# A change to a kernel

A Trainium2 kernel in raw Bass. Each change is traced through the code before it is run; then its result is given, and at the end why.

## The inputs

From the reference program:

~~~python
kernel_name = 'mk_seq_preln_d1_jaxref_r2_0b256b'
~~~

The reference program's inputs, by name, type and shape:

~~~text
L0_attn_x: float32 [8, 2048, 512]
L0_attn_A_log: float32 [512, 16]
L0_attn_D: float32 [512]
L0_attn_x_proj_w: float32 [96, 512]
L0_attn_dt_proj_w: float32 [512, 64]
L0_attn_dt_proj_b: float32 [512]
L0_ffn_weight_q: int8 [512, 512]
L0_ffn_weight_scale: float32 [512]
L0_ffn_bias: float32 [512]
~~~

## The kernel

This version passes the check below. Parts that the changes do not touch are left out, as marked.

~~~python
import concourse.bass as bass
from concourse import mybir
from contextlib import ExitStack
PERIOD = 1000
PLACES = {
        "act_b": (-254, -225, -223, -180, -180, -169, -139, -106, -105, -62, -29, 24, 33, 33, 72, 72, 108,
        108, 146, 157, 241, 241, 241, 241, 252, 361, 367, 382, 382, 385, 401, 518, 554, 554, 554, 555, 564,
        565, 582, 590, 675, 700),
        "add_b": (1370,),
        "add_c": (2141,),
        "aggr0": (-1134,),
        "amax": (1155,),
        "ascale": (1263,),
        "b_c": (-452,),
        "bc_out": (-478,),
        "bias_p": (20000, 20001, 20002, 20003),
        "carry": (32, 51, 110, 154, 208, 294, 329, 354, 528, 560, 594, 645, 663, 754, 829, 932),
        "centre": (1370, 1370, 1371, 1380),
        "d_t": (-442, -407, -375, -369),
        "decay": (-186, -185, -149, -113, -61, -58, -33, -7, -6, 30, 37, 37, 37, 37, 62, 62, 62, 109, 129,
        139, 142, 142, 142, 142, 180, 197, 197, 197, 222, 222, 222, 280, 280, 284, 299, 303, 347, 347, 414,
        470, 472, 509, 515, 515, 520, 530, 530, 537, 600, 633, 635, 635, 662, 662, 662, 662, 662, 662, 662,
# ... lines 23 to 79 left out
FIRST = {
# ... lines 81 to 152 left out
LAST = {
# ... lines 154 to 196 left out
def build(nc, cs, dg, b4, x, a_log, d_skip, wxp, wdt, dt_b, wq, ws, bias, out):
# ... lines 198 to 202 left out
    ALU = mybir.AluOpType
    ACT = mybir.ActivationFunctionType
    B, LB, D, NS = x.shape[0], 2048, 512, 16
    L = 512
    T = L // 128
    KB = D // 128
    NCH = B * LB // L
    CPB = LB // L
    END = NCH - 1
    MAGIC = 12582912.0
    NX = 4
    ROWS = {2: 4, 5: 4, 8: 4, 11: 4, 14: 4, 15: 2}
    DIAG = tuple(ROWS)
    SCALED = tuple(n for n in range(NS) if ROWS.get(n, 0) < T)
    BYACT = tuple((n, j) for n in SCALED for j in range(ROWS.get(n, 0), T))
    NPB = 3
    NXP = 1
    NXA = T - NXP
    NB, NDG = len(SCALED), len(DIAG)
    W = NDG * T * 128
    NA, ND, NG, NR = 7, 3, 2, 4
    xf = x.rearrange("b l d -> (b l) d")
    of = out.rearrange("b l d -> (b l) d")
    AX = mybir.AxisListType
    ctx = ExitStack()
    with ctx:
        def sb(name, shape, dt=fp32):
            return ctx.enter_context(nc.sbuf_tensor(name, shape, dt))
        def ps(name, shape, dt=fp32):
            return ctx.enter_context(nc.psum_tensor(name, shape, dt))
        def sem(name):
            return ctx.enter_context(nc.semaphore(name))
        X = [sb(f"X{i}", [128, T, D]) for i in range(NX)]
        XN = [sb(f"XN{i}", [128, T, D]) for i in range(2)]
        DEL = [sb(f"DEL{i}", [128, KB, L]) for i in range(2)]
        CB = sb("CB", [128, 4 * NG, L])
        XT = sb("XT", [128, KB, L])
        XP = sb("XP", [97, L])
        BC = [sb(f"BC{i}", [128, T, NS]) for i in range(2)]
        A = [sb(f"A{i}", [128, KB, L]) for i in range(NA)]
        DB = [sb(f"DB{i}", [128, T, D]) for i in range(ND)]
        DG = sb("DG", [128, NR, T, 128])
        CAR = sb("CAR", [128, NS, KB])
        C = sb("C", [128, T, D])
        QT = sb("QT", [128, T, KB, 128], bf16)
        ST = sb("ST", [128, T, 6])
        MV = sb("MV", [128, T, 2])
        SX = sb("SX", [128, 3, T])
        SM = sb("SM", [128, 4, T])
        PW = sb("PW", [128, 4, T])
        RO = sb("RO", [128, 4, T])
        AM = sb("AM", [128, 4, T])
        ones = sb("ones", [128, 128])
        eps = sb("eps", [128, 2])
        idf = sb("idf", [128, 128])
        wqb = sb("wqb", [128, KB, D], bf16)
        wxs = sb("wxs", [128, KB, 96])
        wds = sb("wds", [97, D])
        al = sb("al", [128, KB, NS])
        ae = sb("ae", [128, KB, NS])
        an = sb("an", [128, KB, NS])
        dd = sb("dd", [128, KB, 128])
        dks = sb("dks", [128, KB])
        wsb = sb("wsb", [128, D])
        bib = sb("bib", [128, D])
        one = sb("one", [1, 128], bf16)
        big = sb("big", [1, D], bf16)
        CQ = C[:, 0:T // 2, :].rearrange("p t d -> p (t d)").bitcast(int16)
        CT = C[:, T // 2:T, :].rearrange("p t d -> p (t d)").bitcast(int16).rearrange("p (b r) -> p b r", r=128)
        PB = [ps(f"PB{i}", [128, L]) for i in range(NPB)]
        Y = [ps(f"Y{i}", [128, D]) for i in range(T)]
        PM = ps("PM", [128, 512])
        s_w = sem("s_w")
        s_w2 = sem("s_w2")
        s_w3 = sem("s_w3")
        s_xl = [sem(f"s_xl{i}") for i in range(NX)]
        s_x0 = [sem(f"s_x0{j}") for j in range(T)]
        s_id = sem("s_id")
        s_one = sem("s_one")
        s_zero = sem("s_zero")
        s_zd = [sem(f"s_zd{i}") for i in range(2)]
        s_ae = sem("s_ae")
        s_an = sem("s_an")
        s_wb = sem("s_wb")
        s_db = sem("s_db")
        s_car = sem("s_car")
        s_mul = sem("s_mul")
        s_mg = sem("s_mg")
        s_cs = sem("s_cs")
        s_cb = [sem(f"s_cb{i}") for i in range(NG)]
        s_dgs = sem("s_dgs")
        s_dgl = [sem(f"s_dgl{i}") for i in range(NR)]
        s_dd = sem("s_dd")
        s_dy = sem("s_dy")
        s_y = sem("s_y")
        s_exp = sem("s_exp")
        s_tb = sem("s_tb")
        s_th = sem("s_th")
        s_scan = sem("s_scan")
        s_bn = sem("s_bn")
        s_ag = sem("s_ag")
        s_nm = sem("s_nm")
        s_sq = sem("s_sq")
        s_rs = sem("s_rs")
        s_sh = sem("s_sh")
        s_lv = sem("s_lv")
        s_st = sem("s_st")
        s_xn = sem("s_xn")
        s_xnp = sem("s_xnp")
        s_xt = sem("s_xt")
        s_xe = sem("s_xe")
        s_xd = sem("s_xd")
        s_xp = sem("s_xp")
        s_xpe = sem("s_xpe")
        s_bct = sem("s_bct")
        s_bce = sem("s_bce")
        s_dt = sem("s_dt")
        s_del = sem("s_del")
        s_dlt = sem("s_dlt")
        s_du = sem("s_du")
        s_c = sem("s_c")
        s_cl = sem("s_cl")
        s_am = sem("s_am")
        s_la = sem("s_la")
        s_ro = sem("s_ro")
        s_ir = sem("s_ir")
        s_qu = sem("s_qu")
        s_as = sem("s_as")
        s_k = sem("s_k")
        s_pv = sem("s_pv")
        s_z = sem("s_z")
        s_zm = sem("s_zm")
        s_ep = sem("s_ep")
        s_big = sem("s_big")
        s_qt = sem("s_qt")
        s_tr = sem("s_tr")
        s_qe = sem("s_qe")
        s_mm = sem("s_mm")
        s_o = sem("s_o")
        s_xb = sem("s_xb")
        s_fp = sem("s_fp")
        s_fv = sem("s_fv")
        s_end = sem("s_end")
        s_oa = sem("s_oa")
        s_op = sem("s_op")
        s_b4 = sem("s_b4")
        s_xo = [sem(f"s_xo{i}") for i in range(2)]
        s_ab = [sem(f"s_ab{i}") for i in range(2)]
        s_ac = [sem(f"s_ac{i}") for i in range(2)]
        block = ctx.enter_context(nc.Block())
        def bank(p, i):
            return PM if p else Y[i]
        def bank_q(p, j):
            return PM if p < END else Y[j]
        def place(name, i, p):
            if p == 0 and i < len(FIRST.get(name, ())):
                return FIRST[name][i]
            if p == END and name in LAST:
                return PERIOD * p + LAST[name][i]
            return PERIOD * p + PLACES[name][i]
        def run(**tasks):
            for _, name, i, p in sorted((place(name, i, p), name, i, p) for name in tasks
                                        for i in range(len(PLACES[name])) for p in range(NCH)):
                tasks[name](p, i)
        def car_done(s):
            full, k = divmod(s + 1, NS)
            return (full - full // CPB) * NS + (k if full % CPB != CPB - 1 else 0)
        def scaled(s):
            full, k = divmod(s + 1, NS)
            return full * NB + len([n for n in SCALED if n < k])
        def loaded(p):
            return 16 * (p // NX + (1 if p % NX else 0))
        def rows(p):
            return XN[(p + 1) % 2] if p == END else C
        def diag_unit(e):
            return NS * (e // NDG) + DIAG[e % NDG]
        def scaled_unit(m):
            return NS * (m // NB) + SCALED[m % NB]
        @block.sync
        def _(sp):
            def load(p):
                i = p % NX
                if p >= NX:
                    sp.wait_ge(s_xo[(p - NX) % 2], 16 * ((p - NX) // 2 + 1))
                    sp.wait_ge(s_c, T * (p - NX + 1))
                sp.dma_start(X[i][:, :, :], xf[p * L:(p + 1) * L, :].rearrange("(t p) d -> p t d", p=128))\
                  .then_inc(s_xl[i], 16)
            def later(p):
                if p >= 2:
                    load(p)
            def store_c(p):
                sp.wait_ge(s_xpe, p + 1)
                if p >= 2:
                    for q in range(4 * p - 4 - NG, 4 * p - 4):
                        sp.wait_ge(s_cb[q % NG], 16 * (q // NG + 1))
                sp.dma_start(cs[p % 2], XP[80:96, :]).then_inc(s_cs, 16)
            def load_c(p, q):
                sp.wait_ge(s_cs, 16 * (p + 1))
                i = 4 * p + q
                if i >= NG:
                    sp.wait_ge(s_mul, 4 * (i - NG) + 4)
                sp.dma_start(CB[:, 4 * (i % NG):4 * (i % NG) + 4, :],
                             cs[p % 2, 4 * q:4 * q + 4, :].partition_broadcast(128)).then_inc(s_cb[i % NG], 16)
            def store_g(p):
                sp.wait_ge(s_bce, p + 1)
                if p <= 1:
                    sp.wait_ge(s_zd[p], 16)
                if p >= 2:
                    for e in range(NDG * (p - 2), NDG * (p - 1)):
                        sp.wait_ge(s_dgl[e % NR], 16 * (e // NR + 1))
                diagonals = dg[p % 2, 0:128 * (W + 1)].rearrange("(p w) -> p w", w=W + 1)[:, 0:W]\
                    .rearrange("p (n j c) -> p n j c", n=NDG, c=128)
                for d, n in enumerate(DIAG):
                    sp.dma_start(diagonals[:, d, :, 0], BC[p % 2][:, :, n], allow_slow_non_contiguous=True)\
                      .then_inc(s_dgs, 16)
            def load_g(p, d):
                e = NDG * p + d
                sp.wait_ge(s_dgs, 16 * NDG * (p + 1))
                if e >= NR:
                    sp.wait_ge(s_tb, 4 * diag_unit(e - NR) + 4)
                elif e == NR - 1:
                    sp.wait_ge(s_zd[1], 16)
                sp.dma_start(DG[:, e % NR, :, :],
                             dg[p % 2, 0:128 * W].rearrange("(p n j c) -> p n j c", p=128, n=NDG, c=128)[:, d, :, :])\
                  .then_inc(s_dgl[e % NR], 16)
            def put_x(p):
                if p == END:
                    return
                sp.wait_ge(s_y, T * (p + 1))
                sp.dma_start(of[p * L:(p + 1) * L, :].rearrange("(t p) d -> p t d", p=128), X[p % NX][:, :, :])\
                  .then_inc(s_xo[p % 2], 16)
            def turn(p):
                if p == END:
                    return
                sp.wait_ge(s_c, T * (p + 1))
                sp.dma_start_transpose(CT, CQ).then_inc(s_tr, 16)
            def blank(i, r):
                sp.dma_start(dg[i, 0:128 * W].rearrange("(p n w) -> p n w", p=128, n=NDG),
                             DG[:, r, :, :].rearrange("p j c -> p (j c)").unsqueeze(1).broadcast_to([128, NDG, T * 128]))\
                  .then_inc(s_zd[i], 16)
# ... lines 443 to 452 left out
            def late(p, i):
                if p:
                    return
                if i == 1:
                    blank(1, NR - 1)
# ... lines 458 to 467 left out
            def put_last(p, j):
                if p == END:
                    sp.wait_ge(s_fp if j < 2 else s_fv, j % 2 + 1)
                    sp.dma_start(of[p * L + j * 128:p * L + (j + 1) * 128, :], rows(p)[:, j, :]).then_inc(s_end, 16)
            run(put_last=put_last, late=late, turn=lambda p, i: turn(p), load=lambda p, i: later(p), store_c=lambda p, i: store_c(p), load_c=load_c,
                store_g=lambda p, i: store_g(p), load_g=load_g, put_x=lambda p, i: put_x(p))
# ... lines 474 to 480 left out
        def _(gp):
# ... lines 482 to 493 left out
            gp.wait_ge(s_one, 1)
            gp.affine_select(out=idf[:, :], in_=ones[:, :], compare_op=ALU.is_equal, fill=0.0,
                             base=0, pattern=[[-1, 128]], channel_multiplier=1).then_inc(s_id, 1)
            def shift0(p):
                gp.wait_ge(s_rs, p + 1)
                if p >= 1:
                    gp.wait_ge(s_xn, NXA * p)
                gp.tensor_tensor(SM[:, 3, :], SM[:, 2, :], SM[:, 1, :], ALU.mult).then_inc(s_sh, 1)
            def xn_p(p, i):
                j = NXA + i
                if i == 0:
                    gp.wait_ge(s_sh, p + 1)
                    if p >= 2:
                        gp.wait_ge(s_tb, 4 * NS * (p - 1))
                gp.tensor_scalar(XN[p % 2][:, j, :], X[p % NX][:, j, :], SM[:, 2, j:j + 1], SM[:, 3, j:j + 1],
                                 ALU.mult, ALU.add).then_inc(s_xnp, 1)
                if p == 0 and i == NXP - 1:
                    skip()
            def skip():
                gp.wait_ge(s_ae, 1)
                gp.tensor_scalar(an[:, :, :], ae[:, :, :], -1.0, 1.0, ALU.mult, ALU.mult).then_inc(s_an, 1)
                gp.wait_ge(s_id, 1)
                gp.wait_ge(s_w, 80)
                for g in range(KB):
                    gp.tensor_scalar(dd[:, g, :], idf[:, :], dks[:, g:g + 1], 1.0, ALU.mult, ALU.mult).then_inc(s_dd, 1)
            def ascale(p):
                if p >= 1:
                    gp.wait_ge(s_st, p)
                gp.wait_ge(s_ir, p + 1)
                gp.tensor_tensor(PW[:, 3, :], PW[:, 1, :], RO[:, 3, :], ALU.mult).then_inc(s_qu, 1)
                gp.wait_ge(s_qu, p + 1)
                gp.tensor_tensor(RO[:, 1, :], PW[:, 3, :], RO[:, 2, :], ALU.add).then_inc(s_as, 1)
                gp.wait_ge(s_as, p + 1)
                gp.wait_ge(s_pv, p + 1)
                gp.tensor_tensor(AM[:, 0, :], RO[:, 0, :], RO[:, 1, :], ALU.mult).then_inc(s_z, 1)
                gp.wait_ge(s_z, p + 1)
                if p >= 1:
                    gp.wait_ge(s_oa, T * p)
                gp.tensor_scalar(AM[:, 1, :], AM[:, 0, :], 2e-6 * D, 1.0 / (254.0 * D), ALU.max, ALU.mult).then_inc(s_zm, 1)
            def step(p):
                if p == END:
                    gp.wait_ge(s_st, p)
                gp.wait_ge(s_k, p + 1)
                gp.tensor_tensor(AM[:, 3, :], AM[:, 2, :], RO[:, 0, :], ALU.mult).then_inc(s_st, 1)
            def times_c(k, n):
                s = NS * k + n
                if s == NS * NCH - 1:
                    gp.wait_ge(s_cb[s // 4 % NG], 16 * (s // 4 // NG + 1))
                    for g in range(KB):
                        gp.wait_ge(s_scan, 4 * s + g + 1)
                        gp.tensor_tensor(A[s % NA][:, g, :], A[s % NA][:, g, :], CB[:, s % (4 * NG), :],
                                         ALU.mult).then_inc(s_mg, 1)
                    return
                if k % CPB != CPB - 1:
                    gp.wait_ge(s_car, car_done(s))
                else:
                    gp.wait_ge(s_scan, 4 * (s + 1))
                gp.wait_ge(s_cb[s // 4 % NG], 16 * (s // 4 // NG + 1))
                gp.tensor_tensor(A[s % NA][:, :, :], A[s % NA][:, :, :],
                                 CB[:, s % (4 * NG), :].unsqueeze(1).broadcast_to([128, KB, L]), ALU.mult).then_inc(s_mul, 1)
            def centre(p, j):
                if p == END:
                    return
                if j == 0:
                    gp.wait_ge(s_st, p + 1)
                    gp.wait_ge(s_nm, p + 1)
                gp.tensor_scalar(CQ[:, j * D:(j + 1) * D], X[p % NX][:, j, :], SX[:, 1, j:j + 1], AM[:, 3, j:j + 1],
                                 ALU.add, ALU.mult).then_inc(s_c, 1)
            def scale_p(p):
                if p == END:
                    return
                gp.wait_ge(s_oa, T * (p + 1))
                gp.wait_ge(s_w3, 32)
                gp.tensor_tensor(C[:, :, :], C[:, :, :], wsb[:, :].unsqueeze(1).broadcast_to([128, T, D]), ALU.mult)\
                  .then_inc(s_op, 1)
            def add_b(p):
                if p == END:
                    return
                if p == 0:
                    gp.wait_ge(s_b4, 16)
                gp.wait_ge(s_xo[p % 2], 16 * (p // 2 + 1))
                gp.dma_start(of[p * L:(p + 1) * L, :].rearrange("(p t) d -> p (t d)", p=128),
                             b4.rearrange("t d -> (t d)").partition_broadcast(128), accum_op=ALU.add).then_inc(s_ab[p % 2], 16)
            def add_c(p):
                if p == END:
                    return
                gp.wait_ge(s_op, p + 1)
                gp.wait_ge(s_ab[p % 2], 16 * (p // 2 + 1))
                gp.dma_start(of[p * L:(p + 1) * L, :].rearrange("(t p) d -> p t d", p=128), C[:, :, :],
                             accum_op=ALU.add).then_inc(s_ac[p % 2], 16)
            def bias_p(p, j):
                if p == END:
                    gp.wait_ge(s_cl, T)
                    gp.wait_ge(s_w3, 32)
                    gp.tensor_tensor(X[p % NX][:, j, :], X[p % NX][:, j, :], bib[:, :], ALU.add).then_inc(s_xb, 1)
            def last_p(p, j):
                if p == END:
                    gp.wait_ge(s_o, j + 1)
                    gp.wait_ge(s_xb, j + 1)
                    gp.tensor_tensor(rows(p)[:, j, :], rows(p)[:, j, :], X[p % NX][:, j, :], ALU.add).then_inc(s_fp, 1)
            run(bias_p=bias_p, last_p=last_p, shift0=lambda p, i: shift0(p), xn_p=xn_p, ascale=lambda p, i: ascale(p), step=lambda p, i: step(p), centre=centre,
                times_c=times_c, scale_p=lambda p, i: scale_p(p), add_b=lambda p, i: add_b(p), add_c=lambda p, i: add_c(p))
        @block.scalar
        def _(act):
            act.preload_act_table_set("natural_log_exp_and_others")
            def decay(k, i):
                n, g = divmod(i, KB)
                s = NS * k + n
                if n == 0:
                    act.wait_ge(s_del, KB * k + g + 1)
                    if k == 0:
                        act.wait_ge(s_an, 1)
                if g == 0 and s >= NA:
                    act.wait_ge(s_th, 4 * (s - NA + 1))
                act.activation(A[s % NA][:, g, :], DEL[k % 2][:, g, :], ACT.Exp, scale=an[:, g, n:n + 1])\
                   .then_inc(s_exp, 1)
            def carry(k, n):
                s = NS * k + n
                if k % CPB != CPB - 1:
                    act.wait_ge(s_scan, 4 * (s + 1))
                    act.activation(CAR[:, n, :], A[s % NA][:, :, L - 1], ACT.Copy).then_inc(s_car, 1)
            def act_b(k, i):
                n, j = BYACT[i]
# ... lines 617 to 621 left out
                if j == ROWS.get(n, 0):
                    if m >= ND:
                        act.wait_ge(s_tb, 4 * scaled_unit(m - ND) + 4)
                i = act.activation(DB[m % ND][:, j, :], XN[k % 2][:, j, :], ACT.Copy, scale=BC[k % 2][:, j, n:n + 1])
                if j == T - 1:
                    i.then_inc(s_db, 1)
            def log0(p):
                act.wait_ge(s_ag, T * (p + 1))
                if p == 0:
                    act.wait_ge(s_one, 3)
                else:
                    act.wait_ge(s_sh, p)
                act.activation(SM[:, 0, :], MV[:, :, 1], ACT.Ln, bias=eps[:, 0:1]).then_inc(s_ep, 1)
                act.activation(SM[:, 1, :], MV[:, :, 0], ACT.Copy, scale=-1.0).then_inc(s_ep, 1)
            def rstd0(p):
                act.wait_ge(s_ep, 2 * p + 2)
                if p >= 1:
                    act.wait_ge(s_xn, NXA * p)
                    act.wait_ge(s_xnp, NXP * p)
                act.activation(SM[:, 2, :], SM[:, 0, :], ACT.Exp, scale=-0.5).then_inc(s_rs, 1)
            def square(p, j):
                act.wait_ge(s_y, T * p + j + 1)
                if j == 0:
                    act.wait_ge(s_wb, 2)
                    if p == END:
                        act.wait_ge(s_tb, 4 * NS * p)
                    elif p >= 1:
                        act.wait_ge(s_ac[(p - 1) % 2], 16 * ((p - 1) // 2 + 1))
                        act.wait_ge(s_pv, p)
                act.activation(rows(p)[:, j, :], X[p % NX][:, j, :], ACT.Square, bias=SX[:, 0, j:j + 1], scale=-float(D),
                               accum_out=SX[:, 2, j:j + 1]).then_inc(s_sq, 1)
            def var1(p):
                act.wait_ge(s_sq, T * (p + 1))
                if p >= 1:
                    act.wait_ge(s_c, T * p)
                    act.wait_ge(s_st, p)
                act.activation(PW[:, 0, :], SX[:, 2, :], ACT.Ln, bias=eps[:, 0:1], scale=1.0 / D ** 3).then_inc(s_lv, 1)
                act.activation(SX[:, 1, :], SX[:, 0, :], ACT.Copy, scale=-1.0 / D).then_inc(s_nm, 1)
                act.wait_ge(s_lv, p + 1)
                act.activation(RO[:, 0, :], PW[:, 0, :], ACT.Exp, scale=-0.5).then_inc(s_pv, 1)
            def root(p):
                act.wait_ge(s_am, p + (T if p == END else 1))
                if p >= 1:
                    act.wait_ge(s_as, p)
                act.activation(PW[:, 2, :], PW[:, 1, :], ACT.Ln, bias=eps[:, 1:2]).then_inc(s_la, 1)
                act.wait_ge(s_la, p + 1)
                act.activation(RO[:, 2, :], PW[:, 2, :], ACT.Exp, scale=0.5).then_inc(s_ro, 1)
            def xn(p, j):
                if j == 0:
                    act.wait_ge(s_sh, p + 1)
                    if p >= 2:
                        act.wait_ge(s_tb, 4 * NS * (p - 1))
                act.activation(XN[p % 2][:, j, :], X[p % NX][:, j, :], ACT.Identity, bias=SM[:, 3, j:j + 1],
                               scale=SM[:, 2, j:j + 1]).then_inc(s_xn, 1)
                if p == 0 and j == NXA - 1:
                    act.wait_ge(s_w, 80)
                    act.activation(ae[:, :, :], al[:, :, :], ACT.Exp).then_inc(s_ae, 1)
            def xt_out(p, g):
                n = KB * p + g
                if p > 0 or g % 2 == 0:
                    act.wait_ge(s_xt, n + 1)
                    if g == 0 and p >= 1:
                        act.wait_ge(s_dy, T * p)
                    act.activation(XT[:, g, :], bank(p, g)[:, :], ACT.Copy).then_inc(s_xe, 1)
                if p == 0 and g == KB - 1:
                    act.preload_act_table_set("softplus")
            def xp_out(p):
                act.wait_ge(s_xp, p + 1)
                if p >= 1:
                    act.wait_ge(s_dt, KB * p)
                    act.wait_ge(s_cs, 16 * p)
                act.activation(XP[0:96, :], PM[0:96, :], ACT.Copy).then_inc(s_xpe, 1)
            def bc_out(p):
                act.wait_ge(s_bct, p + 1)
                if p >= 2:
                    act.wait_ge(s_dgs, 16 * NDG * (p - 1))
                act.activation(BC[p % 2][:, :, :], PM[:, :].rearrange("p (t e) -> p t e", t=T)[:, :, 64:80],
                               ACT.Copy).then_inc(s_bce, 1)
            def delta(p, g):
                act.wait_ge(s_dt, KB * p + g + 1)
                if g == 0 and p >= 2:
                    act.wait_ge(s_exp, 4 * NS * (p - 1))
                    act.wait_ge(s_dlt, T * (p - 1))
                act.activation(DEL[p % 2][:, g, :], bank(p, g)[:, :], ACT.Softplus).then_inc(s_del, 1)
                if g == KB - 1:
                    act.preload_act_table_set("natural_log_exp_and_others")
            def scale_a(p, j):
                if p == END:
                    return
                act.wait_ge(s_mm, T * p + j + 1)
                act.wait_ge(s_k, p + 1)
                act.activation(C[:, j, :], bank_q(p, j)[:, :], ACT.Copy, scale=AM[:, 1, j:j + 1]).then_inc(s_oa, 1)
            def qt_out(p, j):
                if p == END:
                    act.wait_ge(s_qt, j + 1)
                    if j == 0:
                        act.wait_ge(s_mm, T * p)
                    act.activation(QT[:, j, :, :].rearrange("p k l -> p (k l)"), Y[j][:, :], ACT.Copy,
                                   bias=-MAGIC).then_inc(s_qe, 1)
                elif j == 0:
                    act.wait_ge(s_tr, 16 * (p + 1))
                    if p >= 1:
                        act.wait_ge(s_mm, T * p)
                    act.activation(QT[:, :, :, :].rearrange("p t k l -> p (t k l)"), CT.rearrange("p b r -> p (b r)"), ACT.Copy)\
                       .then_inc(s_qe, 1)
            run(xn=xn, square=square, log0=lambda p, i: log0(p), rstd0=lambda p, i: rstd0(p), var1=lambda p, i: var1(p), root=lambda p, i: root(p),
                xt_out=xt_out, delta=delta,
                xp_out=lambda p, i: xp_out(p), bc_out=lambda p, i: bc_out(p),
                qt_out=qt_out, scale_a=scale_a, decay=decay, act_b=act_b,
                carry=carry)
        @block.tensor
        def _(pe):
            pe.wait_ge(s_id, 1)
            for i in range(40):
                pe.transpose(PM[:, 0:128], idf[:, :], idf[:, :])
            def tb(k, i):
                n, g = divmod(i, KB)
                s = NS * k + n
                if g == 0:
                    if n in DIAG:
                        pe.wait_ge(s_du, T * (k + 1))
                        e = NDG * k + DIAG.index(n)
                        pe.wait_ge(s_dgl[e % NR], 16 * (e // NR + 1))
                    if n in SCALED:
                        pe.wait_ge(s_db, scaled(s))
                u = 4 * s + g
                if u >= NPB:
                    pe.wait_ge(s_scan, u - NPB + 1)
                for j in range(T):
                    if j < ROWS.get(n, 0):
                        i = pe.matmul(PB[u % NPB][:, j * 128:(j + 1) * 128], XN[k % 2][:, j, g * 128:(g + 1) * 128],
                                      DG[:, (NDG * k + DIAG.index(n)) % NR, j, :], start=True, stop=True)
                    else:
                        i = pe.transpose(PB[u % NPB][:, j * 128:(j + 1) * 128],
                                         DB[(scaled(s) - 1) % ND][:, j, g * 128:(g + 1) * 128], idf[:, :])
                i.then_inc(s_tb, 1)
            def th(k, i):
                n, j = divmod(i, T)
                s = NS * k + n
                if j == 0:
                    if s == NS * NCH - 1:
                        pe.wait_ge(s_mg, KB)
                    else:
                        pe.wait_ge(s_mul, s + 1)
                if n == 0:
                    if k >= 1:
                        pe.wait_ge(s_y, T * (k - 1) + j + 1)
                    else:
                        pe.wait_ge(s_dd, KB)
                    for g in range(KB):
                        i = pe.matmul(Y[j][:, g * 128:(g + 1) * 128], XT[:, g, j * 128:(j + 1) * 128], dd[:, g, :],
                                      start=(g == 0), stop=False, skip_group_check=True)
                    i.then_inc(s_dy, 1)
                for g in range(KB):
                    i = pe.matmul(Y[j][:, g * 128:(g + 1) * 128], A[s % NA][:, g, j * 128:(j + 1) * 128], idf[:, :],
                                  is_transpose=True, start=False, stop=(n == NS - 1), skip_group_check=True)
                i.then_inc(s_th, 1)
            def idle(p, i):
                if p == END:
                    if i == 0:
                        pe.wait_ge(s_y, T * NCH)
                        pe.wait_ge(s_oa, T * END)
                    elif i == 1:
                        pe.wait_ge(s_sq, T * NCH)
                    elif i == 2:
                        pe.wait_ge(s_as, NCH)
                    else:
                        pe.wait_ge(s_k, NCH)
                    for _ in range((16, 22, 12, 6)[i]):
                        pe.transpose(PM[:, 0:128], idf[:, :], idf[:, :])
            def warm(p, i):
                if p == 0:
                    if i == 0:
                        pe.wait_ge(s_bce, 1)
                    for _ in range(8):
                        pe.transpose(PM[:, 0:128], idf[:, :], idf[:, :])
            def x_t(p, g):
                if g == 0:
                    pe.wait_ge(s_xn, NXA * (p + 1))
                    pe.wait_ge(s_xnp, NXP * (p + 1))
                    if p >= 1:
                        pe.wait_ge(s_du, T * p)
                    if p >= 3:
                        pe.wait_ge(s_oa, T * (p - 2))
                elif p:
                    pe.wait_ge(s_xe, KB * p + g - 2)
                for j in range(T):
                    i = pe.transpose(bank(p, g)[:, j * 128:(j + 1) * 128], XN[p % 2][:, j, g * 128:(g + 1) * 128],
                                     idf[:, :])
                i.then_inc(s_xt, 1)
            def x_p(p, g):
                if p == 0:
                    pe.wait_ge(s_xd if g % 2 else s_xe, g // 2 + 1)
                    pe.wait_ge(s_w, 80)
                elif g == 0:
                    pe.wait_ge(s_xe, KB * (p + 1) - 2)
                i = pe.matmul(PM[0:96, :], wxs[:, g, :], XT[:, g, :], start=(g == 0), stop=(g == KB - 1))
                if g == KB - 1:
                    i.then_inc(s_xp, 1)
            def b_c(p):
                pe.wait_ge(s_xpe, p + 1)
                for j in range(T):
                    i = pe.transpose(PM[:, j * 128:j * 128 + 96], XP[0:96, j * 128:(j + 1) * 128], idf[0:96, 0:96])
                i.then_inc(s_bct, 1)
            def d_t(p, g):
                if g == 0:
                    if p == 0:
                        pe.wait_ge(s_xpe, 1)
                        pe.wait_ge(s_one, 5)
                    else:
                        pe.wait_ge(s_bce, p + 1)
                elif p:
                    pe.wait_ge(s_del, KB * p + g)
                pe.matmul(bank(p, g)[:, :], wds[:, g * 128:(g + 1) * 128], XP[:, :], start=True, stop=True)\
                  .then_inc(s_dt, 1)
            def dl_t(p, j):
                if j == 0:
                    pe.wait_ge(s_del, KB * (p + 1))
                elif p:
                    pe.wait_ge(s_du, T * p + j)
                for g in range(KB):
                    i = pe.transpose(bank(p, j)[:, g * 128:(g + 1) * 128], DEL[p % 2][:, g, j * 128:(j + 1) * 128],
                                     idf[:, :])
                i.then_inc(s_dlt, 1)
            def q_t(p, j):
                if p < END:
                    return
                pe.wait_ge(s_cl, j + 1)
                if j == 0:
                    pe.wait_ge(s_big, 2)
                    pe.wait_ge(s_du, T * NCH)
                    pe.wait_ge(s_oa, T * p)
                pe.matmul(Y[j][:, :], one[:, :], big[:, :], start=True, stop=False, skip_group_check=True)
                for g in range(KB):
                    i = pe.matmul(Y[j][:, g * 128:(g + 1) * 128], rows(p)[:, j, g * 128:(g + 1) * 128], idf[:, :],
                                  is_transpose=True, start=False, stop=(g == KB - 1), skip_group_check=True)
                i.then_inc(s_qt, 1)
            def q_mm(p, j):
                n = T * p + j
                if p == END:
                    pe.wait_ge(s_qe, p + j + 1)
                elif j == 0:
                    pe.wait_ge(s_qe, p + 1)
                    pe.wait_ge(s_du, T * min(p + 3, NCH))
                    if p >= 1:
                        pe.wait_ge(s_oa, T * p)
                else:
                    pe.wait_ge(s_oa, n)
                if n == 0:
                    pe.wait_ge(s_wb, 2)
                for g in range(KB):
                    i = pe.matmul(bank_q(p, j)[:, :], QT[:, j, g, :], wqb[:, g, :], start=(g == 0), stop=(g == KB - 1))
                i.then_inc(s_mm, 1)
            run(idle=idle, warm=warm, x_t=x_t, x_p=x_p, d_t=d_t, b_c=lambda p, i: b_c(p), dl_t=dl_t, q_t=q_t, q_mm=q_mm, tb=tb, th=th)
        @block.vector
        def _(dve):
            def weights(p, h):
                if p:
                    return
                dve.wait_ge(s_w2, 16 * (h + 1))
                low = C[:, :, :].rearrange("p t d -> p (t d)").bitcast(int32)\
                    .rearrange("p (k o two) -> p k o two", k=2, two=2)[:, :, :, 0]
                dve.tensor_copy(wqb[:, 2 * h:2 * h + 2, :], low).then_inc(s_wb, 1)
            def xt_d(p, i):
                if p == 0:
                    g = 2 * i + 1
                    dve.wait_ge(s_xt, g + 1)
                    dve.tensor_copy(XT[:, g, :], bank(p, g)[:, :]).then_inc(s_xd, 1)
            def scan(k, i):
                n, g = divmod(i, KB)
                s = NS * k + n
                dve.wait_ge(s_exp, 4 * s + g + 1)
                dve.wait_ge(s_tb, 4 * s + g + 1)
                init = 0.0
                if k % CPB:
                    if g == 0:
                        dve.wait_ge(s_car, car_done(s - NS))
                    init = CAR[:, n, g:g + 1]
                dve.tensor_tensor_scan(A[s % NA][:, g, :], A[s % NA][:, g, :], PB[(4 * s + g) % NPB][:, :], init,
                                       ALU.mult, ALU.add).then_inc(s_scan, 1)
            def gather(p, j):
                dve.wait_ge(s_th, 4 * NS * (p + 1) - 3 + j)
                if j == 0 and p >= 1:
                    dve.wait_ge(s_sq, T * p)
                    dve.wait_ge(s_nm, p)
                dve.scalar_tensor_tensor(X[p % NX][:, j, :], Y[j][:, :], 1.0, X[p % NX][:, j, :], ALU.mult, ALU.add,
                                         accum_out=SX[:, 0, j:j + 1]).then_inc(s_y, 1)
            def stats(p, j):
                n = T * p + j
                if p == 0:
                    dve.wait_ge(s_x0[j], 16)
                elif j == 0:
                    dve.wait_ge(s_xl[p % NX], loaded(p))
                    dve.wait_ge(s_ag, T * p)
                dve.bn_stats(ST[:, j, :], X[p % NX][:, j, :]).then_inc(s_bn, 1)
            def aggr(p):
                dve.wait_ge(s_bn, T * (p + 1))
                if p >= 1:
                    dve.wait_ge(s_ep, 2 * p)
                for i in range(T):
                    dve.bn_aggr(MV[:, i, :], ST[:, i, :]).then_inc(s_ag, 1)
            def du(p, j):
                n = T * p + j
                dve.wait_ge(s_dlt, n + 1)
                dve.tensor_tensor(XN[p % 2][:, j, :], bank(p, j)[:, :], XN[p % 2][:, j, :], ALU.mult).then_inc(s_du, 1)
            def amax(p):
                if p >= 1:
                    dve.wait_ge(s_as, p)
                if p == END:
                    for j in range(T):
                        dve.wait_ge(s_sq, T * p + j + 1)
                        dve.tensor_reduce(PW[:, 1, j:j + 1], rows(p)[:, j, :], AX.X, ALU.max).then_inc(s_am, 1)
                else:
                    dve.wait_ge(s_sq, T * (p + 1))
                    dve.tensor_reduce(PW[:, 1, :], C[:, :, :], AX.X, ALU.max).then_inc(s_am, 1)
            def inv(p):
                dve.wait_ge(s_ro, p + 1)
                if p >= 1:
                    dve.wait_ge(s_qu, p)
                dve.reciprocal(RO[:, 3, :], RO[:, 2, :]).then_inc(s_ir, 1)
            def scales(p):
                dve.wait_ge(s_zm, p + 1)
                if p >= 1:
                    dve.wait_ge(s_st, p)
                dve.reciprocal(AM[:, 2, :], AM[:, 1, :]).then_inc(s_k, 1)
            def last_q(p, j):
                if p == END:
                    dve.wait_ge(s_st, p + 1)
                    dve.wait_ge(s_nm, p + 1)
                    dve.tensor_scalar(rows(p)[:, j, :], X[p % NX][:, j, :], SX[:, 1, j:j + 1], AM[:, 3, j:j + 1],
                                      ALU.add, ALU.mult).then_inc(s_cl, 1)
            def scale_out(p, j):
                n = T * p + j
                if p < END:
                    return
                dve.wait_ge(s_mm, n + 1)
                dve.scalar_tensor_tensor(rows(p)[:, j, :], bank_q(p, j)[:, :], AM[:, 1, j:j + 1], wsb[:, :],
                                         ALU.mult, ALU.mult).then_inc(s_o, 1)
            def last_v(p, i):
                j = i + 2
                if p == END:
                    dve.wait_ge(s_o, j + 1)
                    dve.wait_ge(s_xb, j + 1)
                    dve.tensor_tensor(rows(p)[:, j, :], rows(p)[:, j, :], X[p % NX][:, j, :], ALU.add).then_inc(s_fv, 1)
            run(last_v=last_v, xt_d=xt_d, stats0=stats, aggr0=lambda p, i: aggr(p), gather=gather, du=du, amax=lambda p, i: amax(p),
                scale_out=scale_out, inv=lambda p, i: inv(p), scales=lambda p, i: scales(p),
                weights=weights, last_q=last_q, scan=scan)
_INS = ["x", "a_log", "d_skip", "wxp", "wdt", "dt_b", "wq", "ws", "bias"]
def kernel(L0_attn_x, L0_attn_A_log, L0_attn_D, L0_attn_x_proj_w, L0_attn_dt_proj_w, L0_attn_dt_proj_b,
           L0_ffn_weight_q, L0_ffn_weight_scale, L0_ffn_bias):
    import numpy as _np
    import concourse.bacc as _bacc
    from concourse import mybir as _mybir
    from concourse.bass_utils import run_bass_kernel_spmd as _run
    nc = _bacc.Bacc("TRN2", target_bir_lowering=False, num_devices=1)
    host = [L0_attn_x, L0_attn_A_log, _np.asarray(L0_attn_D).reshape(4, 128).T, _np.asarray(L0_attn_x_proj_w).T, _np.asarray(L0_attn_dt_proj_w).T,
            _np.asarray(L0_attn_dt_proj_b).reshape(1, 512), _np.asarray(L0_ffn_weight_q).T, L0_ffn_weight_scale, L0_ffn_bias]
    arrays, args = {}, []
    for name, a in zip(_INS, host):
        a = _np.ascontiguousarray(a)
        if a.dtype.kind in "iu":
            a = a.astype(_np.int64)
        arrays[f"in_{name}"] = a
        args.append(nc.dram_tensor(f"in_{name}", a.shape, _mybir.dt.from_np(a.dtype), kind="ExternalInput").ap())
    o = nc.dram_tensor("out_0", (8, 2048, 512), _mybir.dt.float32, kind="ExternalOutput").ap()
    cs = nc.dram_tensor("c_rows", (2, 16, 512), _mybir.dt.float32).ap()
    dg = nc.dram_tensor("b_diag", (2, 128 * 3073), _mybir.dt.float32).ap()
    b4 = nc.dram_tensor("bias_rows", (4, 512), _mybir.dt.float32).ap()
    build(nc, cs, dg, b4, *args, o)
    r = _run(nc, [arrays], core_ids=[0])
    return r.results[0]["out_0"]
~~~

## The check

Each version is built for the chip and then run in the instruction-level simulator with its race detector on. The run must end, and the outputs must be finite and agree with the reference within bounds. A version can fail by a data race, a semaphore race, a deadlock, NaN or inf, wrong values, a read of memory that it has not written, or a refusal by the build. The simulator fills memory that was never written with NaN and refuses most reads of bytes that still belong to an earlier tile. The race detector takes semaphore waits and drains, with what follows from them, as order. Queue order serves between TensorE's matmuls and transposes, except in the row-tile case below; on another engine it does not order a compute instruction's write after an earlier compute instruction's read, whatever the distance. It also counts as data races, when nothing orders them, two engines on one PSUM bank and 32-partition quadrant, reads included; two matmuls from different row tiles of one tiling mode into one bank and quadrant; and two Pool instructions in which different Q7 cores both read or both write the same 16 partitions, the cores being counted from each operand's start partition. A wait on an engine's compute instruction covers its earlier compute instructions. Most reads of SBUF or PSUM bytes last written under another tensor's name are refused, padding included.

## Change 1, to the kernel above

~~~diff
--- before.py
+++ after.py
@@ -772,10 +772,17 @@
                         i = pe.matmul(Y[j][:, g * 128:(g + 1) * 128], XT[:, g, j * 128:(j + 1) * 128], dd[:, g, :],
                                       start=(g == 0), stop=False, skip_group_check=True)
                     i.then_inc(s_dy, 1)
+                if j % 2 == 0:
+                    return
                 for g in range(KB):
-                    i = pe.matmul(Y[j][:, g * 128:(g + 1) * 128], A[s % NA][:, g, j * 128:(j + 1) * 128], idf[:, :],
-                                  is_transpose=True, start=False, stop=(n == NS - 1), skip_group_check=True)
-                i.then_inc(s_th, 1)
+                    for h in range(2):
+                        for r in range(2):
+                            c = j - 1 + (r + h) % 2
+                            i = pe.matmul(Y[c][:, g * 128 + 64 * r:g * 128 + 64 * r + 64],
+                                          A[s % NA][64 * r:64 * r + 64, g, c * 128:(c + 1) * 128],
+                                          idf[64 * r:64 * r + 64, 64 * r:64 * r + 64],
+                                          is_transpose=True, start=False, stop=(n == NS - 1), skip_group_check=True)
+                i.then_inc(s_th, 2)
             def idle(p, i):
                 if p == END:
                     if i == 0:
~~~

### Trace

1. The diff has one hunk, inside `th` on TensorE.
- `if j % 2 == 0: return` drops the accumulating transposes and the `s_th` increment for j = 0 and 2.
- For odd j, each g issues four half transposes over (h, r). Each reads partitions 64r..64r+63 of `A[s % NA]` and the block `idf[64r:64r+64, 64r:64r+64]`, and writes `Y[c][:, g*128+64r : +64]` with c in {j-1, j}.
- `s_th` now rises by 2, on odd j only.
- Touched: PSUM banks Y[0..3], `A`, `idf`, `s_th`. `s_dy` and the `XT`/`dd` matmuls keep their code.

2. Do the values stay the same? Before, `Y[j][:, g*128:(g+1)*128]` received the transpose of `A[:, g, j*128:(j+1)*128]`, so output column g*128+q came from partition q of A. Now a [64, 128] input on partitions 64r.. gives a [128, 64] output at columns g*128+64r... For j = 1, `c = j - 1 + (r + h) % 2` gives:
- (h0, r0): Y[0], columns 0..63 of block g
- (h0, r1): Y[1], columns 64..127
- (h1, r0): Y[1], columns 0..63
- (h1, r1): Y[0], columns 64..127

Each half of both banks is written once per g. For j = 3 the same holds for Y[2] and Y[3]. The diagonal block of `idf` is a 64×64 identity, written whole by `affine_select` and awaited by `pe.wait_ge(s_id, 1)`. The arithmetic is unchanged.

3. Is the accumulation state right? At n = 0, `th(k, 0)` still runs the `XT`/`dd` group on Y[0] with `start=(g == 0)` and increments `s_dy` before the return. `th(k, 1)` does so for Y[1], then the halves follow with `start=False`. Both banks have all 512 columns written by then, assuming th index 0 is placed before index 1. The `th` entry of PLACES is left out, but `pe.wait_ge(s_mul, s + 1)` only at j == 0 needs that order already. The fp32 transposes add onto set bits, so this closes.

4. Are the operands legal? Both SBUF operands start at partition 64r, that is 0 or 64, and the output starts at PSUM partition 0. The Trainium skill, "TensorE: Matmul & The Clock Gate", states that the tile's row comes from where the operands start in SBUF and its column from where the output starts, at 0/32/64/96. So r = 0 is row tile 0 and r = 1 is row tile 64, both 64 rows by 128 columns. The output is 64 fp32 columns within one bank. No rule of operand placement is broken on the printed lines.

5. Do the `s_th` counts still meet their waits? The semaphore now takes 2, 4, 6, ... and reaches 4(s+1) after j = 3 of state s.
- `decay`: `act.wait_ge(s_th, 4 * (s - NA + 1))`. For s = 7 it is 4, met after `th` j = 3 of s = 0, whose last matmul finishes after all reads of A[0]. For the last state s = 511 it is 4·505 = 2020, below the total of 4·16·32 = 2048.
- `gather`: `dve.wait_ge(s_th, 4 * NS * (p + 1) - 3 + j)`. For p = 0 the targets are 61, 62, 63, 64. The value goes 60 → 62 → 64. Target 61 is met at 62, after j = 1 of n = 15, which completes Y[0] and Y[1]. Target 63 is met at 64, which completes Y[2] and Y[3]. For p = 31 the targets 2045..2048 are met at 2046 and 2048.

All increments come from one engine in program order, so each wait has one increment that meets it. While `gather` reads Y[0] or Y[1], TensorE writes Y[2] and Y[3], which are other banks.

6. Which waits leave with the early return? None: `s_mul`/`s_mg`, `s_y` and `s_dd` all stand above it. For k ≥ 1, Y[j-1] is guarded by `pe.wait_ge(s_y, T * (k - 1) + j + 1)` in the even call, earlier on the same queue. A deadlock would need work placed between th j and th j+1 on TensorE to depend on `gather` for the even j. The placements are left out, so this cannot be traced and is not weighed.

7. Neighbours on TensorE. The sequence for s = 0, j = 1, g = 0, then g = 1:
- m1: row tile 0 → Y[0], columns 0..63
- m2: row tile 64 → Y[1], columns 64..127
- m3: row tile 0 → Y[1], columns 0..63
- m4: row tile 64 → Y[0], columns 64..127
- m5: row tile 0 → Y[0], columns 128..191

m1/m2 go to different banks, and so do m3/m4. That is the pairing the `(r + h) % 2` term arranges. But m2 and m3 are consecutive, come from row tiles 64 and 0 of the same 64×128 mode, and both write Y[1] on all 128 partitions, so on all four quadrants. m4 and m5 do the same on Y[0], and m1/m4 share Y[0] as well.

8. Does anything order m2 and m3? The inner loops hold no `wait_ge` and no drain. The only increment is `i.then_inc(s_th, 2)` after the sixteenth matmul, and TensorE never waits on `s_th`. The Trainium skill, "PSUM — Partial Sum Buffer", states that different row tiles cannot access one bank at the same time and that software must synchronize them. It also states that two TensorE writes from different row tiles of one tiling mode into one bank and quadrant raise the collision error, and that a different address in the same bank and quadrant still collides. The disjoint columns 64..127 and 0..63 therefore do not help. The check states that queue order between TensorE instructions does not serve across row tiles. The pair m2, m3 is unordered on Y[1].

9. The remaining places. On TensorE, `q_t` and `q_mm` at p = END and `x_t`, `d_t` and `dl_t` at p = 0 use the Y banks with unchanged waits. `q_t` is preceded by `s_cl`, which follows `gather` through `s_st` and `s_nm`. No SBUF or PSUM space is added. The lines of `act_b` and `late` that are left out are not touched by the hunk.

10. Weighing. Values, written-bits, operand placement and `s_th` counts hold. The fault in steps 7 and 8 is in program order on one queue, so it is present on every schedule. It is met in the first `th(0, 1)`, before any output is produced. A refusal of the 64-row transpose by the build would come earlier, but no printed rule points to it. The forecast is a data race, a PSUM bank conflict between row tiles 0 and 64 on the Y banks.

Verdict before the run: it fails with a data race (chance of passing: 6 in 100).

### Result

The version failed with a data race.

~~~text
PsumBankConflict: PSUM bank conflict (core 0): PE WRITE(Y1) and the earlier PE WRITE(Y1) both use PSUM bank 4, partitions 0-31, and nothing orders them: the earlier instruction is PE instruction #250 and engine PE is only synchronized with PE instructions through #228. PSUM collision: two Tensor Engine matmuls from different row tiles (stationary operands at SBUF partitions 64 and 0, tiling mode 64x128) write the same PSUM bank quadrant (partitions 0-127 and 0-127) without ordering. The PE array runs different row tiles of one tiling mode concurrently; on trn2 this is NRT error 1004 (PSUM_COLLISION) at 4 or more fp32 columns per matmul and silently wrong sums at 1-2 columns.
Prior Instruction I-12470 :  PE Matmult out=[dt.float32@Y1_set+64:[[512, 128], [1, 64]]] in=[dt.float32@idf_set+8256:[[128, 64], [1, 64]], dt.float32@A0_set+131200:[[2048, 64], [1, 128]]] start_tensor_calc=False stop_tensor_calc=False is_transpose=True tile_size=(64, 128) tile_position=(64, 0) 
Current Instruction I-12471 :  PE Matmult out=[dt.float32@Y1_set:[[512, 128], [1, 64]]] in=[dt.float32@idf_set:[[128, 64], [1, 64]], dt.float32@A0_set+128:[[2048, 64], [1, 128]]] start_tensor_calc=False stop_tensor_calc=False is_transpose=True tile_size=(64, 128) tile_position=(0, 0) 
~~~

## Trying a fix

Steps 7 and 8 found this fault: #250 is m2 (row tile 64, `Y1_set+64`), I-12471 is m3 (row tile 0, `Y1_set`), bank 4. A repair needs completion ordered wherever a bank changes row tile within the 64×128 mode, within a pair of banks and from one state to the next.

~~~diff
--- before.py
+++ after.py
@@ -299,4 +299,5 @@
         s_tb = sem("s_tb")
         s_th = sem("s_th")
+        s_hf = sem("s_hf")
         s_scan = sem("s_scan")
         s_bn = sem("s_bn")
@@ -775,8 +776,11 @@
                 if j % 2 == 0:
                     return
-                for g in range(KB):
-                    for h in range(2):
+                for h in range(2):
+                    if h:
+                        i.then_inc(s_hf, 1)
+                        pe.wait_ge(s_hf, 2 * s + (j + 1) // 2)
+                    for g in range(KB):
                         for r in range(2):
-                            c = j - 1 + (r + h) % 2
+                            c = j - 1 + (r + h + s) % 2
                             i = pe.matmul(Y[c][:, g * 128 + 64 * r:g * 128 + 64 * r + 64],
                                           A[s % NA][64 * r:64 * r + 64, g, c * 128:(c + 1) * 128],
~~~

Each half pass keeps one row tile per bank. The `s_hf` wait, for 2s+1 or 2s+2, covers the whole first pass before the tiles swap. The term `s` makes the next state start with the assignment the last one ended on, so no swap is unordered there. The count reaches 1024 and assumes `th` runs in order, as `s_th` does. The remaining risk is a fault beyond the first collision, likely in placements left out. Chance of passing: 86 in 100.

The patched version passed the check.

The pass confirms that the `s_hf` wait and the term `s` in `c` together leave no unordered change of row tile within the 64×128 mode on a Y bank; neither was tested alone, and the patched version was not run on a chip. The patch cures the fault and keeps the paired half transposes. It gives up the overlap between the two passes of each call. That `th` runs in index order rested on left-out placements.

## Why change 1 failed

The deciding rule stands in the message and in the Trainium skill, "PSUM — Partial Sum Buffer": different row tiles of one tiling mode must not write one bank and quadrant unsynchronized, even at disjoint columns. The earlier kernel's transposes in `th` used all 128 rows, one tile, so queue order served.

A chip would be harmed: each matmul writes 64 fp32 columns, and both sources give error 1004 from 4 columns up (not run on a chip).

The trace in hindsight. Steps 7 and 8 decided it and hold. The failing run already bore out step 4: the build accepts the 64×128 transposes. The passing run adds what the conflict had hidden. The `s_th` counts of step 5 meet their waits, the early return of step 6 causes no deadlock, and the written-bits of step 3 hold with its assumed order of `th` calls. The values of step 2 also hold in the patched version, where odd s swaps the two passes but each half of each bank is still written once per g.

To carry over. When a matmul or PE transpose is split into row tiles, list bank and row tile for every matmul across loop boundaries, not only within an intended pair. Each bank and quadrant must be written by one row tile of that mode, or a semaphore wait or a drain must separate the writes of different row tiles.
